# A change to a kernel

A Trainium2 kernel in raw Bass. Each change is traced through the code before it is run; then its result is given, and at the end why.

## The inputs

The reference program's inputs, by name, type and shape:

~~~text
x: float32 [64, 32, 512]
itok_B_0_15: int32 [64]
itok_B_6_15: int32 [64]
itok_Bx16_0_63: int32 [64, 16]
itok_B_207_1644: int32 [64]
L0_cond_weights: float32 [16, 32, 32]
L1_cond_base_weight: float32 [512, 512]
L1_cond_base_bias: float32 [512]
L1_cond_lora_A_w: float32 [32, 16, 512]
L1_cond_lora_B_w: float32 [32, 512, 16]
L2_cond_Wq: float32 [4096, 512]
L2_cond_Wk: float32 [1024, 512]
L2_cond_Wv: float32 [1024, 512]
L2_cond_Wo: float32 [512, 4096]
L2_cond_q_norm_w: float32 [128]
L2_cond_k_norm_w: float32 [128]
L2_cond_k_cache: float32 [64, 32, 8, 128]
L2_cond_v_cache: float32 [64, 32, 8, 128]
L3_cond_weights: float32 [16, 32, 32]
~~~

## The kernel

This version passes the check below. Parts that the changes do not touch are left out, as marked.

~~~python
from contextlib import ExitStack
import concourse.bass as bass
import numpy as np
from concourse import mybir
F32 = mybir.dt.float32
F32R = mybir.dt.float32r
I32 = mybir.dt.int32
ALU = mybir.AluOpType
ACT = mybir.ActivationFunctionType
B, C, T = 64, 32, 512
D, HQ, HK = 128, 32, 8
REP = HQ // HK
PAGES, PSIZE, NPP = 64, 32, 16
L = NPP * PSIZE
RANK, LORAS = 16, 32
CONDS = 16
P = 128
BT = P // C
# ... lines 19 to 25 stand in the diff
NU = B * HK
# ... lines 27 to 34 stand in the diff
TWO_PI = 2.0 * np.pi
C1 = 6.28125
C2 = float(np.float32(1.93500518798828125e-3))
# ... lines 38 to 40 left out
def ge(eng, sem, val):
    if not isinstance(val, int) or val > 0:
        eng.wait_ge(sem, val)
def build(nc, x, cond_row, id_row, bt_row, idx_pages, seq_tok, seq_all, w0, w3, wb, bias,
# ... lines 45 to 47 left out
    with ctx:
        def sb(name, shape, dt=F32):
            return ctx.enter_context(nc.sbuf_tensor(name, shape, dt))
        def rounded(name, region_at, offset, n):
            return nc.alloc_sbuf_tensor_at(name, [P, n], F32R, offset=region_at + 4 * offset)
# ... lines 53 to 70 stand in the diff
            at[0] += n
            assert at[0] <= 2 * KV
# ... lines 73 to 79 left out
        a4 = [inK(BT * HC * RANK).rearrange("p (c n) -> p c n", c=HC) for _ in range(4)]
        b4 = [inK(T) for _ in range(4)]
        hT = [inK(P) for _ in range(4)]
        w0_sb = inK(CONDS * C).rearrange("p (k d) -> p k d", k=CONDS)
        la_sb = inK(LORAS * HC * RANK).rearrange("p (k n) -> p k n", k=LORAS)
        CSZ = 27 * T
        atC = -(-nc.sbuf_base // 32) * 32
        regC = sb("regC", [P, CSZ])
        at[0] = 0
        def inC(n):
            at[0] += n
            assert at[0] <= CSZ
            return regC[:, at[0] - n:at[0]]
        def parts(name, n):
            at[0] += n
            assert at[0] <= CSZ
            return rounded(name, atC, at[0] - n, n)[:, :]
# ... lines 97 to 104 left out
        st_sb = [inC(T) for _ in range(2)]
        sq_sb = inC(T)
        qn_sb = qr_sb[0].rearrange("p (k d) -> p k d", k=4)[:, 0:2, :]
        hmask = qr_sb[0][0:BT * RANK, 2 * P:3 * P]
# ... lines 109 to 120 stand in the diff
        ident = sb("ident", [P, P])
        iota = sb("iota", [P, L])
        rowc = sb("rowc", [P, 1])
        seqt = sb("seqt", [P, NT], I32)
        pos = sb("pos", [P, NT])
# ... lines 126 to 138 stand in the diff
        epsc = sb("epsc", [P, 1])
        nmx = sb("nmx", [P, 4])
        rs = sb("rs", [P, 4])
        rinv = sb("rinv", [P, 4])
        hold = sb("hold", [P, 4])
        S = [ctx.enter_context(nc.psum_tensor(f"S{i}", [P, 1024], F32)) for i in range(2)]
        bank4 = [ctx.enter_context(nc.psum_tensor(f"bank{i}", [P, 512], F32)) for i in range(4, 8)]
        bank = [S[0][:, 0:512], S[0][:, 512:1024], S[1][:, 0:512], S[1][:, 512:1024]] + [b[:, :] for b in bank4]
        pTA, pTB, oP, yP = bank[4:8]
        S0 = 512 - 9 * PSIZE
        scores = [S[i][:, S0:S0 + KW] for i in range(2)]
# ... lines 150 to 156 stand in the diff
        s_hmm, s_hT, s_mm1, s_x2 = sem("s_hmm"), sem("s_hT"), sem("s_mm1"), sem("s_x2")
# ... lines 158 to 164 stand in the diff
        s_vp, s_vc = sem("s_vp"), sem("s_vc")
        s_vst = [sem(f"s_vst{i}") for i in range(2)]
# ... lines 167 to 181 stand in the diff
        block = ctx.enter_context(nc.Block())
        @block.sync
        def _(sp):
            SP = [mybir.EngineType.SP]
            for dst, src in ((seqt[:], seq_tok), (invf, invf_c), (rowc[:], row_c), (qn_sb[:, 0, :], qn), (qn_sb[:, 1, :], kn)):
                sp.dma_start(dst, src).then_inc(s_rope_in, 16)
# ... lines 188 to 195 left out
            def load_tile(i, j):
                sp.dma_start(x_sb[j], x[bass.ds(i * 4 + j, 1)].rearrange("a p n -> p (a n)")).then_inc(s_xin[j], 16)
                _, rows = nc.values_load_multi_w_load_instructions(
# ... lines 199 to 210 left out
                    sp.wait_ge(s_mm1, i * 4 - 3 + j)
                    load_tile(i, j)
# ... lines 213 to 219 stand in the diff
            def load_pages(b, par):
                _, pages = nc.values_load_multi_w_load_instructions(
                    btab[0:1, bass.ds(b * NPP, NPP)], engines=SP, min_val=0, max_val=PAGES - 1)
                for n in range(NPP):
                    sp.dma_start(k_sb[par][:, n, :, :].rearrange("p h t -> p (h t)"),
                                 kT_cache[bass.ds(pages[n], 1)].rearrange("a p n -> p (a n)")).then_inc(s_k[par], 16)
            def load_own(b, par):
                sp.dma_start(k_sb[par][:, NPP, :, :].rearrange("p h t -> p (h t)"),
                             qkT_d[bass.ds(b, 1), :, HK:QKB, :].rearrange("a p e n -> p (a e n)")).then_inc(s_k[par], 16)
# ... lines 229 to 235 stand in the diff
            load_pages(0, 0)
            def store_qk(e, t):
                sp.wait_ge(s_qT, e * NT + t + 1)
                sp.dma_start(qkT_d[t * BT:(t + 1) * BT, :, bass.ds(e, 1), :].rearrange("b p a n -> p b (a n)"),
                             st_sb[t % 2].rearrange("p (b n) -> p b n", b=BT)).then_inc(s_qst[t % 2], 16)
            with sp.Fori(0, (QKB - 2) // 2) as ee:
                for k in range(2):
                    e = ee * 2 + k
                    for t in range(NT):
                        store_qk(e, t)
                        if t == NT - LAG:
                            sp.dma_start(w_raw[k],
                                         wqk[bass.ds(e + 2, 1)].rearrange("a p c n -> p (a c n)")).then_inc(s_w, 16)
            with sp.Fori(QKB - 2, QKB) as e:
                for t in range(NT):
                    store_qk(e, t)
            for j in range(2):
# ... lines 253 to 286 stand in the diff
            PL = [mybir.EngineType.Pool]
            pool.wait_ge(s_small, SMALL)
            pool.wait_ge(s_wts, 2 * WTS)
            def pick(i, j):
                ge(pool, s_hmm, i * 4 - 3 + j)
                _, rows = nc.values_load_multi_w_load_instructions(
                    ids[0:1, bass.ds(i * 16 + 4 * j, BT)], engines=PL, min_val=0, max_val=LORAS - 1)
                for b in range(BT):
                    nc.gpsimd.tensor_copy(a4[j][:, :, b * RANK:(b + 1) * RANK],
                                          la_sb[:, bass.ds(rows[b], 1), :].rearrange("p a (c r) -> p (a c) r", c=HC))\
                        .then_inc(s_pick[j], 1)
            for j in range(4):
                pick(0, j)
            with pool.Fori(1, NT // 4) as i:
                for j in range(4):
                    pick(i, j)
# ... lines 303 to 322 stand in the diff
                qv = qr_sb[t % 4].rearrange("p (h d) -> p h d", h=4)
                for lo, hi in ((0, HD), (HD, 0)):
                    nc.gpsimd.tensor_tensor(qv[:, :, lo:lo + HD], t1_sb[t % 2][:, :, lo:lo + HD],
                                            t2_sb[t % 2][:, :, hi:hi + HD], ALU.add).then_inc(s_qr, 1)
            for t in range(NT):
                add_halves(0, t)
            with pool.Fori(1, QKB) as e:
# ... lines 330 to 351 stand in the diff
                _, cs = nc.values_load_multi_w_load_instructions(
                    cond[0:1, bass.ds(tile * BT, BT)], engines=[mybir.EngineType.Activation], min_val=0, max_val=CONDS - 1)
                for b in range(BT):
                    at = slice(b * C, (b + 1) * C)
                    nc.scalar.copy(dst[at, at], table[at, bass.ds(cs[b], 1), :].rearrange("p a d -> p (a d)")).then_inc(done, 1)
            def tile1a(i, last):
                for j in range(4):
                    act.wait_ge(s_tx1, i * 4 + j + 1)
                    nc.scalar.copy(x1T_sb[j], bank[4 + j]).then_inc(s_x1T, 1)
                    if not last:
                        pick(bd0[j], w0_sb, i * 4 + (4 + j), s_pick0[j])
                for j in range(4):
                    act.wait_ge(s_tx2, i * 4 + j + 1)
                    nc.scalar.copy(x2T_hi[:, :, bass.ds((i * 4 + j) * P, P)],
                                   bank[4 + j].rearrange("p (c n) -> p c n", c=HC)).then_inc(s_x2T, 1)
# ... lines 367 to 373 stand in the diff
                if c == 0:
                    act.wait_ge(s_w, 16 * block + 16)
                at = slice(c * T, (c + 1) * T)
                nc.scalar.copy(w_hi[k][:, at], w_raw[k][:, at]).then_inc(s_whi, 1)
# ... lines 378 to 430 left out
            def split_k(n, u, pair):
                b, h = u // HK % 2, u % HK
# ... lines 433 to 462 stand in the diff
                exps(u, u)
# ... lines 464 to 469 stand in the diff
                for u in range(ROT):
# ... lines 471 to 477 stand in the diff
            def link(ins):
                chain[0] += 1
                ins.then_inc(s_dve, 1)
                dve.wait_ge(s_dve, chain[0])
            def tile1a(i):
                for j in range(4):
                    dve.wait_ge(s_mm0, i * 4 + j + 1)
                    nc.vector.tensor_tensor(x1_sb[j], bank[j], x_sb[j], ALU.add).then_inc(s_x1, 1)
# ... lines 486 to 494 left out
            def x2_low(i):
                for j in range(4):
                    at = bass.ds((i * 4 + j) * P, P)
                    dve.wait_ge(s_x2T, i * 4 + j + 1)
                    nc.vector.tensor_tensor(x2T_lo[:, :, at], bank[4 + j].rearrange("p (c n) -> p c n", c=HC),
                                            x2T_hi[:, :, at].bitcast(F32), ALU.subtract).then_inc(s_x2lo, 1)
            def split_w(block, k, c):
                dve.wait_ge(s_whi, block * HC + (c + 1))
                at = slice(c * T, (c + 1) * T)
                nc.vector.tensor_tensor(w_lo[k][:, at], w_raw[k][:, at], w_hi[k][:, at].bitcast(F32), ALU.subtract)\
                    .then_inc(s_wlo, 1)
# ... lines 506 to 512 stand in the diff
            for k in range(2):
                for c in range(HC):
# ... lines 515 to 534 left out
            for c in range(HC):
                split_w(VB, 0, c)
# ... lines 537 to 543 stand in the diff
                for half, sign in ((0, 1.0), (HD, -1.0)):
                    w = qn_sb[:, k, half:half + HD].unsqueeze(1).to_broadcast([P, NT, HD])
                    nc.vector.tensor_tensor(tabs[:, 2 * k, :, half:half + HD], cos3, w, ALU.mult)
                    last = nc.vector.scalar_tensor_tensor(out=tabs[:, 2 * k + 1, :, half:half + HD], in0=sin3, scalar=sign,
# ... lines 548 to 550 left out
            def rotate(e, t, k):
# ... lines 552 to 556 left out
                for m, dst in ((0, t1_sb), (1, t2_sb)):
                    for h in range(4):
                        last = nc.vector.scalar_tensor_tensor(
# ... lines 560 to 574 left out
            def make_mask(b, par):
                nc.vector.tensor_scalar(mask[par][:, 0:L], iota[:], seqf[:, bass.ds(b, 1)], NEG, ALU.is_ge, ALU.mult)\
                    .then_inc(s_mask, 1)
            def split_k(n, u):
# ... lines 579 to 587 stand in the diff
                    dve.wait_ge(s_mask, b + 1)
# ... lines 589 to 636 stand in the diff
                for u in range(ROT):
                    step(g + 1, u, g)
# ... lines 639 to 645 stand in the diff
                for c in range(4):
                    last = nc.tensor.transpose(dst[:, c * P:(c + 1) * P], src[:, c * P:(c + 1) * P], ident[:])
                return last
            def tile1a(i):
# ... lines 650 to 658 left out
                for j in range(4):
                    pe.wait_ge(s_x1T, i * 4 + j + 1)
                    pe.wait_ge(s_pick[j], i * 4 + 4)
                    for c in range(HC):
                        last = nc.tensor.matmul(bank[4 + j][0:BT * RANK, 0:P], a4[j][:, c, :],
# ... lines 664 to 710 left out
            pe.wait_ge(s_vc, VB * NT)
# ... lines 712 to 715 left out
                block_qk(ee * 2 + 1, 1, False)
                block_qk(ee * 2 + 2, 0, False)
# ... lines 718 to 723 stand in the diff
                    for at in halves:
# ... lines 725 to 778 stand in the diff
                for u in range(ROT, UG):
                    step(g, u, None)
                for u in range(ROT):
# ... lines 782 to 790 stand in the diff
    import concourse.bacc as bacc
# ... lines 792 to 798 left out
    arrays = {
# ... lines 800 to 806 left out
        "w0": np.tile(np.asarray(L0_cond_weights).transpose(1, 0, 2), (BT, 1, 1)),
        "w3": np.tile(np.asarray(L3_cond_weights).transpose(1, 0, 2), (BT, 1, 1)),
        "wb": np.asarray(L1_cond_base_weight).reshape(T, HC, P).transpose(2, 1, 0),
        "bias": np.asarray(L1_cond_base_bias).reshape(1, T),
        "lora_a": lora_a,
# ... lines 812 to 818 stand in the diff
        "v_cache": np.asarray(L2_cond_v_cache).reshape(PAGES * PSIZE, HK * D),
        "ident_c": np.eye(P, dtype=np.float32),
        "iota_c": np.tile(np.arange(L, dtype=np.float32), (P, 1)),
        "row_c": (np.arange(P) % C).astype(np.float32).reshape(P, 1),
        "invf_c": np.tile((1.0 / 10000.0 ** (np.arange(0, D, 2) / D)).astype(np.float32), (P, 1)),
# ... lines 824 to 832 left out
~~~

## The check

Each version is built for the chip and then run in the instruction-level simulator with its race detector on. The run must end, and the outputs must be finite and agree with the reference within bounds. A version can fail by a data race, a semaphore race, a deadlock, NaN or inf, wrong values, a read of memory that it has not written, or a refusal by the build. The simulator fills memory that was never written with NaN and refuses most reads of bytes that still belong to an earlier tile. The race detector takes semaphore waits and drains, with what follows from them, as order. Queue order serves between TensorE's matmuls and transposes, except in the row-tile case below; on another engine it does not order a compute instruction's write after an earlier compute instruction's read, whatever the distance. It also counts as data races, when nothing orders them, two engines on one PSUM bank and 32-partition quadrant, reads included; two matmuls from different row tiles of one tiling mode into one bank and quadrant; and two Pool instructions in which different Q7 cores both read or both write the same 16 partitions, the cores being counted from each operand's start partition. A wait on an engine's compute instruction covers its earlier compute instructions. Most reads of SBUF or PSUM bytes last written under another tensor's name are refused, padding included.

## Change 1, to the kernel above

~~~diff
--- before.py
+++ after.py
@@ -19,7 +19,6 @@
 NT = B // BT
 HC = T // P
 KW = (NPP + 1) * PSIZE
-PW = 5 * P
 QKB = HQ // 4 + HK // 4
 VB = HK // 4
 UG = BT * HK
@@ -27,8 +26,10 @@
 SPLIT_AT = 5
 SPLIT_LAG = 4
 LAG = 3
-ROT = 9
-WO_HEADS = [0, 5, 5, 5, 5, 5, 5, 2]
+ROT = 24
+H2 = HQ // 2
+WO_AT = {UG - 2: 0, UG - 1: 2, 0: 4, 1: 6, 2: 8, 3: 11, 4: 14, 5: H2}
+WO_SPLIT = 8
 SCALE = 1.0 / float(np.sqrt(D))
 EPS = 1e-6
 NEG = -1e30
@@ -53,18 +54,27 @@
         def sem(name):
             return ctx.enter_context(nc.semaphore(name))
         qkT_d = nc.dram_tensor("qkT_d", (B, D, QKB, P), F32, kind="Internal").ap()
-        v_d = nc.dram_tensor("v_d", (NT * P, HK * D), F32, kind="Internal").ap()
+        v_d = nc.dram_tensor("v_d", (REP, NT * P, VB, D), F32, kind="Internal").ap()
+        oT_d = nc.dram_tensor("oT_d", (NT, D, BT, T), F32, kind="Internal").ap()
         x2_d = nc.dram_tensor("x2_d", (NT, P, T), F32, kind="Internal").ap()
         atA = -(-nc.sbuf_base // 32) * 32
         regA = sb("regA", [P, HQ * T])
         x2T_hi, x2T_lo = (rounded(f"x2T_{part}", atA, i * HC * NT * P, HC * NT * P)[:, :].rearrange("p (c n) -> p c n", c=HC)
                           for i, part in enumerate(("hi", "lo")))
-        wo_sb = regA[:, :].rearrange("p (h n) -> p h n", h=HQ)
-        KSZ, VSZ = (NPP + 1) * HK * PSIZE, 5 * HK * D
-        KV = KSZ + VSZ
+        WSZ = H2 * T
+        wo_hi, wo_lo = (rounded(f"wo_{part}", atA, i * WSZ, WSZ)[:, :] for i, part in enumerate(("hi", "lo")))
+        wo_raw = regA[:, WSZ:2 * WSZ]
+        KSZ, VSZ, OSZ = (NPP + 1) * HK * PSIZE, 4 * HK * D, VB * D
+        KV = KSZ + VSZ + OSZ
+        atK = -(-nc.sbuf_base // 32) * 32
         regK = sb("regK", [P, 2 * KV])
         k_sb = [regK[:, i * KV:i * KV + KSZ].rearrange("p (s h t) -> p s h t", s=NPP + 1, h=HK) for i in range(2)]
-        v_sb = [regK[:, i * KV + KSZ:(i + 1) * KV].rearrange("p (k n) -> p k n", k=5) for i in range(2)]
+        v_sb = [regK[:, i * KV + KSZ:i * KV + KSZ + VSZ].rearrange("p (k n) -> p k n", k=4) for i in range(2)]
+        vo_sb = [regK[:, i * KV + KSZ + VSZ:(i + 1) * KV] for i in range(2)]
+        wo3_raw = regK[:, 0:WSZ]
+        wo3_lo = rounded("wo3_lo", atK, 0, WSZ)[:, :]
+        o3_raw = [regK[:, KV + i * H2 * P:KV + (i + 1) * H2 * P] for i in range(2)]
+        o3_parts = [rounded(f"o3_{part}", atK, KV + (2 + i) * H2 * P, H2 * P)[:, :] for i, part in enumerate(("hi", "lo"))]
         tabs = regK[:, KV:KV + 4 * NT * D].rearrange("p (k t d) -> p k t d", k=4, t=NT)
         at = [0]
         def inK(n):
@@ -109,12 +119,17 @@
         invf, seqi = qr_sb[0][:, 3 * P:3 * P + D // 2], qr_sb[0][:, 3 * P + D // 2:4 * P].bitcast(I32)
         idxi = qr_sb[1][:, 0:B * 4].bitcast(I32)
         at[0] = 0
-        oT = inC(HQ * P).rearrange("p (h n) -> p h n", h=HQ)
-        p_sb = [inC(PW) for _ in range(4)]
-        pT_sb = [inC(PW) for _ in range(2)]
+        oT_hi, oT_lo = (parts(f"oT_{part}", H2 * P) for part in ("hi", "lo"))
+        o3_hi, o3_lo = ((x, y) for x, y in zip((oT_hi, oT_lo), o3_parts))
+        p_sb = [inC(KW) for _ in range(4)]
+        po_sb = [inC(P) for _ in range(2)]
+        pT_sb = [inC(L) for _ in range(2)]
+        pTo_sb = inC(P)
+        ones = inC(P)
+        o_st = inC(T)
         x2r = inC(T)
-        x3_sb = inC(T)
         q_sb = [inC(HK * P) for _ in range(2)]
+        xy = [o_st, x2r]
         k_hi, k_lo, q_hi, q_lo = ([parts(f"{name}{i}", n) for i in range(2)]
                                   for name, n in (("k_hi", KW), ("k_lo", KW), ("q_hi", P), ("q_lo", P)))
         mask = [sb(f"mask{i}", [P, KW]) for i in range(2)]
@@ -126,13 +141,13 @@
         seqf = sb("seqf", [P, B])
         HD = D // 2
         ang, turns, red = (regK[:, KV + (i + 4) * NT * HD:KV + (i + 5) * NT * HD] for i in range(3))
-        idx_all = sb("idx_all", [P, B * 4], I32)
+        idx_all = sb("idx_all", [P, (B + 1) * 4], I32)
         idx = [sb(f"idx{i}", [P, 4], I32) for i in range(4)]
         cond = sb("cond", [1, B], I32)
         ids = sb("ids", [1, B], I32)
         btab = sb("btab", [1, B * NPP], I32)
         w3_sb = sb("w3_sb", [P, CONDS, C])
-        bd3 = sb("bd3", [P, P])
+        bd3 = [pT_sb[i][:, 0:P] for i in range(2)]
         ss = sb("ss", [P, 4, 4])
         sd = sb("sd", [P, 4, 4])
         rstd = sb("rstd", [P, 4, 4])
@@ -150,7 +165,7 @@
         s_small, s_rope_in = sem("s_small"), sem("s_rope_in")
         s_wts = sem("s_wts")
         s_xin = [sem(f"s_xin{j}") for j in range(4)]
-        s_ones, s_zero = sem("s_ones"), sem("s_zero")
+        s_ones, s_zero, s_zero3 = sem("s_ones"), sem("s_zero"), sem("s_zero3")
         s_pick = [sem(f"s_pick{j}") for j in range(4)]
         s_pick0 = [sem(f"s_pick0{j}") for j in range(4)]
         s_mm0, s_x1, s_tx1, s_x1T = sem("s_mm0"), sem("s_x1"), sem("s_tx1"), sem("s_x1T")
@@ -158,7 +173,7 @@
         s_tx2, s_x2T = sem("s_tx2"), sem("s_x2T")
         s_x2st = [sem(f"s_x2st{j}") for j in range(4)]
         s_ang, s_sin, s_tab, s_dve = sem("s_ang"), sem("s_sin"), sem("s_tab"), sem("s_dve")
-        s_vz, s_pad, s_idx0 = sem("s_vz"), sem("s_pad"), sem("s_idx0")
+        s_idx0 = sem("s_idx0")
         s_w, s_whi, s_wlo = sem("s_w"), sem("s_whi"), sem("s_wlo")
         s_x2lo = sem("s_x2lo")
         s_khi, s_klo = sem("s_khi"), sem("s_klo")
@@ -167,15 +182,22 @@
         s_pj, s_ss, s_sd, s_rstd = sem("s_pj"), sem("s_ss"), sem("s_sd"), sem("s_rstd")
         s_rot, s_qr, s_tq, s_qT = sem("s_rot"), sem("s_qr"), sem("s_tq"), sem("s_qT")
         s_qst = [sem(f"s_qst{i}") for i in range(2)]
-        s_wo_in, s_idx = sem("s_wo_in"), sem("s_idx")
+        s_wo_in, s_wohi, s_wolo = sem("s_wo_in"), sem("s_wohi"), sem("s_wolo")
+        s_idx = sem("s_idx")
         s_k = [sem(f"s_k{i}") for i in range(2)]
         s_v = [sem(f"s_v{i}") for i in range(2)]
         s_vs = [sem(f"s_vs{i}") for i in range(2)]
-        s_mask, s_qk, s_mx, s_exp = sem("s_mask"), sem("s_qk"), sem("s_mx"), sem("s_exp")
-        s_ri, s_p, s_ta, s_tb = sem("s_ri"), sem("s_p"), sem("s_ta"), sem("s_tb")
-        s_evA, s_evB, s_pv, s_oev = sem("s_evA"), sem("s_evB"), sem("s_pv"), sem("s_oev")
-        s_wo, s_x3, s_bd3, s_l3 = sem("s_wo"), sem("s_x3"), sem("s_bd3"), sem("s_l3")
-        s_out, s_outst, s_x2r = sem("s_out"), sem("s_outst"), sem("s_x2r")
+        s_qhi, s_qp = sem("s_qhi"), sem("s_qp")
+        s_mask, s_qk, s_mx, s_exp, s_ri, s_p = (sem(f"s_{x}") for x in ("mask", "qk", "mx", "exp", "ri", "p"))
+        s_ta, s_tb, s_evA, s_evB = sem("s_ta"), sem("s_tb"), sem("s_evA"), sem("s_evB")
+        s_pv, s_po = sem("s_pv"), sem("s_po")
+        s_ohi, s_oev, s_ost, s_ostst = sem("s_ohi"), sem("s_oev"), sem("s_ost"), sem("s_ostst")
+        s_wo, s_x2r, s_x2y, s_x2yst = sem("s_wo"), sem("s_x2r"), sem("s_x2y"), sem("s_x2yst")
+        s_o3 = [sem(f"s_o3{i}") for i in range(2)]
+        s_xy = [sem(f"s_xy{i}") for i in range(2)]
+        s_o3hi, s_o3lo, s_wo3, s_x3 = sem("s_o3hi"), sem("s_o3lo"), sem("s_wo3"), sem("s_x3")
+        s_bd3 = [sem(f"s_bd3{i}") for i in range(2)]
+        s_l3, s_out, s_outst = sem("s_l3"), sem("s_out"), sem("s_outst")
         SMALL = 16 * 8
         WTS = 16 * 4
         KLOAD = 16 * (NPP + 2)
@@ -213,7 +235,8 @@
             for j in range(VB):
                 for t in range(NT):
                     sp.wait_ge(s_vc, j * NT + t + 1)
-                    sp.dma_start(v_d[t * P:(t + 1) * P, j * T:(j + 1) * T], st_sb[t % 2]).then_inc(s_vst[t % 2], 16)
+                    sp.dma_start(v_d[:, t * P:(t + 1) * P, j, :].rearrange("r p d -> p r d"),
+                                 st_sb[t % 2].rearrange("p (r d) -> p r d", r=REP)).then_inc(s_vst[t % 2], 16)
                 sp.wait_ge(s_vp, (j + 1) * NT)
                 sp.wait_ge(s_w, 16 * (2 + j))
                 sp.dma_start(w_raw[j], wqk[j].rearrange("p c n -> p (c n)")).then_inc(s_w, 16)
@@ -229,7 +252,9 @@
                 sp.dma_start(q_sb[par][:, :],
                              qkT_d[bass.ds(b, 1), :, 0:HK, :].rearrange("a p e n -> p (a e n)")).then_inc(s_k[par], 16)
             def load_own_v(b, par):
-                sp.dma_start(v_sb[par][0:C, 4, :], v_d[bass.ds(b * C, C), :]).then_inc(s_vs[par], 16)
+                for r in range(REP):
+                    sp.dma_start(vo_sb[par][r * C:(r + 1) * C, :],
+                                 v_d[r, bass.ds(b * C, C), :, :].rearrange("p j d -> p (j d)")).then_inc(s_vs[par], 16)
             sp.wait_ge(s_x2T, NT)
             for j in range(4):
                 sp.wait_ge(s_x2st[j], 16 * (NT // 4))
@@ -253,34 +278,63 @@
                 sp.wait_ge(s_qst[j], 16 * QKB * NT // 2)
                 sp.wait_ge(s_vst[j], 16 * VB * NT // 2)
             load_own(0, 0)
-            sp.wait_ge(s_vz, 1)
             load_own_v(0, 0)
             load_pages(1, 1)
             load_own(1, 1)
-            sp.wait_ge(s_vz, 2)
             load_own_v(1, 1)
-            for h in range(4):
-                sp.dma_start(wo_sb[:, h * 8:(h + 1) * 8, :], wo[:, h * 8:(h + 1) * 8, :]).then_inc(s_wo_in, 16)
+            sp.dma_start(wo_raw, wo[0]).then_inc(s_wo_in, 16)
             def group(g, first, last):
-                for k in range(2 if last else 4):
-                    b = g * 4 + (k + 2)
-                    par = k % 2
-                    sp.wait_ge(s_klo, g * UG + HK * (k + 1))
-                    load_pages(b, par)
-                    load_own(b, par)
-                    sp.wait_ge(s_pv, g * UG + HK * (k + 1))
-                    load_own_v(b, par)
-                    if k == 1 and not first:
-                        sp.wait_ge(s_out, g)
-                        sp.dma_start(out[bass.ds(g - 1, 1)].rearrange("a p n -> p (a n)"), x3_sb).then_inc(s_outst, 16)
-                ge(sp, s_outst, g * 16)
-                sp.dma_start(x2r, x2_d[bass.ds(g, 1)].rearrange("a p n -> p (a n)")).then_inc(s_x2r, 16)
+                for k in range(BT):
+                    b = g * BT + (k + 2)
+                    if not (last and k >= 2):
+                        sp.wait_ge(s_klo, g * UG + HK * (k + 1))
+                        load_pages(b, k % 2)
+                        sp.wait_ge(s_qp, g * UG + HK * (k + 1))
+                        load_own(b, k % 2)
+                        sp.wait_ge(s_po, g * (2 * BT) + 2 * (k + 1))
+                        load_own_v(b, k % 2)
+                    sp.wait_ge(s_ost, g * BT + (k + 1))
+                    sp.dma_start(oT_d[bass.ds(g, 1), :, k, :].rearrange("a p n -> p (a n)"), o_st).then_inc(s_ostst, 16)
+                    if last and k == 2:
+                        sp.wait_ge(s_klo, NU - HK)
+                        sp.wait_ge(s_po, NU // 4 - 2)
+                        sp.dma_start(wo3_raw, wo[1]).then_inc(s_wo_in, 16)
+                    if k == 0 and not first:
+                        sp.wait_ge(s_x2y, g)
+                        sp.dma_start(x2_d[bass.ds(g - 1, 1)].rearrange("a p n -> p (a n)"), x2r).then_inc(s_x2yst, 16)
+                    if k == 1:
+                        ge(sp, s_x2yst, g * 16)
+                        sp.dma_start(x2r, x2_d[bass.ds(g, 1)].rearrange("a p n -> p (a n)")).then_inc(s_x2r, 16)
             group(0, True, False)
             with sp.Fori(1, NT - 1) as g:
                 group(g, False, False)
             group(NT - 1, False, True)
-            sp.wait_ge(s_out, NT)
-            sp.dma_start(out[NT - 1], x3_sb).then_inc(s_outst, 16)
+            sp.wait_ge(s_klo, NU)
+            sp.wait_ge(s_po, NU // 4)
+            sp.wait_ge(s_ostst, 16 * B)
+            def load_o(g, i):
+                sp.dma_start(o3_raw[i], oT_d[bass.ds(g, 1)].rearrange("a p b n -> p (a b n)")).then_inc(s_o3[i], 16)
+            def load_xy(g, i):
+                sp.dma_start(xy[i], x2_d[bass.ds(g, 1)].rearrange("a p n -> p (a n)")).then_inc(s_xy[i], 16)
+            def store_out(g, i):
+                sp.wait_ge(s_out, g + 1)
+                sp.dma_start(out[bass.ds(g, 1)].rearrange("a p n -> p (a n)"), xy[i]).then_inc(s_outst, 16)
+            for i in range(2):
+                load_o(i, i)
+            sp.wait_ge(s_x2y, NT)
+            sp.dma_start(x2_d[NT - 1], x2r).then_inc(s_x2yst, 16)
+            sp.wait_ge(s_x2yst, 16 * NT)
+            for i in range(2):
+                load_xy(i, i)
+            with sp.Fori(0, NT // 2 - 1) as gg:
+                for i in range(2):
+                    sp.wait_ge(s_o3lo, gg * 2 + (i + 1))
+                    load_o(gg * 2 + (i + 2), i)
+                    store_out(gg * 2 + i, i)
+                    sp.wait_ge(s_outst, gg * 32 + (16 * i + 16))
+                    load_xy(gg * 2 + (i + 2), i)
+            for i in range(2):
+                store_out(NT - 2 + i, i)
             sp.wait_ge(s_outst, 16 * NT)
         @block.gpsimd
         def _(pool):
@@ -303,20 +357,19 @@
             pool.wait_ge(s_x2T, NT)
             for j in range(4):
                 pool.wait_ge(s_x2st[j], 16 * (NT // 4))
-            nc.gpsimd.memset(v_sb[0][:, 4, :], 0.0).then_inc(s_vz, 1)
             def next_idx(b, k):
                 nc.gpsimd.tensor_copy(idx[k][:], idx_all[:, bass.ds(b * 4, 4)]).then_inc(s_idx, 1)
-            def gather_v(k, par):
-                for m in range(4):
-                    nc.gpsimd.indirect_dma_start(
-                        out=v_sb[par][:, m, :], out_offset=None, in_=v_cache,
-                        in_offset=bass.IndirectOffsetOnAxis(ap=idx[k][:, m:m + 1], axis=0)).then_inc(s_v[par], 16)
+            def gather_v(k, par, m):
+                nc.gpsimd.indirect_dma_start(
+                    out=v_sb[par][:, m, :], out_offset=None, in_=v_cache,
+                    in_offset=bass.IndirectOffsetOnAxis(ap=idx[k][:, m:m + 1], axis=0)).then_inc(s_v[par], 16)
             pool.wait_ge(s_idx0, 1)
             next_idx(0, 0)
             next_idx(1, 1)
             next_idx(2, 2)
             pool.wait_ge(s_idx, 2)
-            gather_v(0, 0)
+            for m in range(4):
+                gather_v(0, 0, m)
             def add_halves(e, t):
                 pool.wait_ge(s_rot, e * NT + t + 1)
                 ge(pool, s_tq, e * NT + t - 3)
@@ -330,22 +383,46 @@
                 for t in range(NT):
                     add_halves(e, t)
             pool.wait_ge(s_tq, QKB * NT)
-            for i in range(4):
-                nc.gpsimd.memset(p_sb[i][:, KW:PW], 0.0).then_inc(s_pad, 1)
-            nc.gpsimd.memset(v_sb[1][:, 4, :], 0.0).then_inc(s_vz, 1)
-            gather_v(1, 1)
-            def group(g, last):
-                for k in range(2 if last else 4):
-                    b = g * 4 + (k + 2)
-                    pool.wait_ge(s_idx, b + 1)
-                    pool.wait_ge(s_pv, g * UG + HK * (k + 1))
-                    if not (last and k == 1):
+            nc.gpsimd.memset(ones, 1.0).then_inc(s_ones, 1)
+            pool.wait_ge(s_ones, 5)
+            for m in range(4):
+                gather_v(1, 1, m)
+            def split_q(n, u, pair):
+                b, h = u // HK % 2, u % HK
+                if h == 0:
+                    pool.wait_ge(s_k[b], pair * KLOAD + KLOAD)
+                ge(pool, s_qk, n - 1)
+                q = q_sb[b][:, h * P:(h + 1) * P]
+                nc.gpsimd.tensor_tensor(q_hi[u % 2], q, ones, ALU.mult).then_inc(s_qhi, 1)
+                pool.wait_ge(s_qhi, n + 1)
+                nc.gpsimd.tensor_tensor(q_lo[u % 2], q, q_hi[u % 2].bitcast(F32), ALU.subtract).then_inc(s_qp, 1)
+            def step(g, u):
+                n = g * UG + u
+                fixed = isinstance(n, int)
+                if not (fixed and n + 4 >= NU):
+                    split_q(n + 4, u + 4, g * 2 + (u + 4) // (2 * HK))
+                k, m = (u - 10) // HK, (u - 10) % HK
+                if m < 4 and not (fixed and not 2 <= g * BT + k + 2 < B):
+                    if m == 0:
+                        b = g * BT + (k + 2)
+                        pool.wait_ge(s_idx, b + 1)
+                        pool.wait_ge(s_po, g * (2 * BT) + 2 * (k + 1))
                         next_idx(b + 1, (k + 3) % 4)
-                    gather_v((k + 2) % 4, k % 2)
-            group(0, False)
-            with pool.Fori(1, NT - 1) as g:
-                group(g, False)
-            group(NT - 1, True)
+                    gather_v((k + 2) % 4, k % 2, m)
+            for u in range(4):
+                split_q(u, u, 0)
+            for u in range(ROT):
+                step(0, u)
+            with pool.Fori(0, NT - 1) as g:
+                for u in range(ROT, UG):
+                    step(g, u)
+                for u in range(ROT):
+                    step(g + 1, u)
+            for u in range(ROT, UG):
+                step(NT - 1, u)
+            pool.wait_ge(s_po, NU // 4)
+            for i in range(2):
+                nc.gpsimd.memset(bd3[i], 0.0).then_inc(s_zero3, 1)
         @block.scalar
         def _(act):
             def pick(dst, table, tile, done):
@@ -367,7 +444,7 @@
                     act.dma_start(x2_d[bass.ds(i * 4 + j, 1)].rearrange("a p n -> p (a n)"), x2_sb[j]).then_inc(s_x2st[j], 16)
             act.wait_ge(s_small, SMALL)
             act.wait_ge(s_wts, 2 * WTS)
-            act.wait_ge(s_zero, 5)
+            act.wait_ge(s_zero, 4)
             for j in range(4):
                 pick(bd0[j], w0_sb, j, s_pick0[j])
             def split_w(block, k, c):
@@ -433,30 +510,41 @@
                 if h == 0:
                     act.wait_ge(s_k[b], pair * KLOAD + KLOAD)
                 ge(act, s_qk, n - 1)
-                nc.scalar.copy(k_hi[u % 2].rearrange("p (s t) -> p s t", t=PSIZE), k_sb[b][:, :, h, :])
-                nc.scalar.copy(q_hi[u % 2], q_sb[b][:, h * P:(h + 1) * P]).then_inc(s_khi, 1)
+                nc.scalar.copy(k_hi[u % 2].rearrange("p (s t) -> p s t", t=PSIZE), k_sb[b][:, :, h, :]).then_inc(s_khi, 1)
             def exps(n, u):
                 act.wait_ge(s_mx, n + 1)
-                nc.scalar.activation(p_sb[u % 4][:, 0:KW], p_sb[u % 4][:, 0:KW], ACT.Exp, bias=nmx[:, u % 4:u % 4 + 1],
+                p = p_sb[u % 4]
+                nc.scalar.activation(p, p, ACT.Exp, bias=nmx[:, u % 4:u % 4 + 1],
                                      scale=-1.0, accum_out=rs[:, u % 4:u % 4 + 1]).then_inc(s_exp, 1)
-            def out_head(n, u):
-                act.wait_ge(s_pv, n + 1)
-                b, h = u // HK % BT, u % HK
-                nc.scalar.copy(oT[:, h * REP:(h + 1) * REP, b * C:(b + 1) * C],
-                               oP[:, 0:P].rearrange("p (r s) -> p r s", r=REP)).then_inc(s_oev, 1)
+            def out_heads(g, u):
+                q = (u - 5) // 4
+                act.wait_ge(s_po, g * HK + (q + 1))
+                if q % 2 == 0:
+                    if q == 0:
+                        ge(act, s_wo, g)
+                    b = q // 2
+                    nc.scalar.copy(oT_hi.rearrange("p (r n) -> p r n", n=P)[:, :, b * C:(b + 1) * C],
+                                   oP.rearrange("p (r s) -> p r s", s=C)).then_inc(s_ohi, 1)
+                else:
+                    ge(act, s_ostst, g * (16 * BT) + 16 * (q // 2))
+                    nc.scalar.copy(o_st, oP).then_inc(s_ost, 1)
+            def split_wo(half, h, raw):
+                if h == 0:
+                    act.wait_ge(s_wo_in, 16 * half + 16)
+                at = slice(h * T, (h + 1) * T)
+                nc.scalar.copy(wo_hi[:, at], raw[:, at]).then_inc(s_wohi, 1)
             def step(g, u):
                 n = g * UG + u
-                if not (isinstance(n, int) and n + 4 >= NU):
+                fixed = isinstance(n, int)
+                if not (fixed and n + 4 >= NU):
                     split_k(n + 4, u + 4, g * 2 + (u + 4) // (2 * HK))
                 act.wait_ge(s_ta, n + 1)
                 ge(act, s_pv, n - 1)
-                nc.scalar.copy(pT_sb[u % 2][:, 0:4 * P], pTA).then_inc(s_evA, 1)
-                if not (isinstance(n, int) and n + 2 >= NU):
+                nc.scalar.copy(pT_sb[u % 2], pTA).then_inc(s_evA, 1)
+                if not (fixed and n + 2 >= NU):
                     exps(n + 2, u + 2)
-                if not (isinstance(n, int) and n == 0):
-                    out_head(n - 1, (u - 1) % UG)
-                if u == ROT + 1:
-                    pick(bd3, w3_sb, g, s_bd3)
+                if u % 4 == 1 and not (fixed and n == 1):
+                    out_heads(g, u)
             for u in range(2):
                 split_k(u, u, 0)
             for u in range(2):
@@ -464,6 +552,8 @@
                 split_k(u + 2, u + 2, 0)
             for u in range(ROT):
                 step(0, u)
+                if 0 <= u - WO_SPLIT < H2:
+                    split_wo(0, u - WO_SPLIT, wo_raw)
             with act.Fori(0, NT - 1) as g:
                 for u in range(ROT, UG):
                     step(g, u)
@@ -471,7 +561,23 @@
                     step(g + 1, u)
             for u in range(ROT, UG):
                 step(NT - 1, u)
-            out_head(NU - 1, UG - 1)
+            out_heads(NT - 1, UG + 1)
+            def high(g, i):
+                act.wait_ge(s_o3[i], (g - i) * 8 + 16)
+                ge(act, s_wo3, g - 1)
+                nc.scalar.copy(o3_hi[i].rearrange("p (r b s) -> p b r s", b=BT, s=C),
+                               o3_raw[i].rearrange("p (b r s) -> p b r s", b=BT, s=C)).then_inc(s_o3hi, 1)
+                ge(act, s_l3, g - 1)
+                pick(bd3[i], w3_sb, g, s_bd3[i])
+            act.wait_ge(s_wo, NT)
+            act.wait_ge(s_zero3, 2)
+            high(0, 0)
+            for h in range(H2):
+                split_wo(1, h, wo3_raw)
+            high(1, 1)
+            with act.Fori(1, NT // 2) as gg:
+                for i in range(2):
+                    high(gg * 2 + i, i)
         @block.vector
         def _(dve):
             chain = [0]
@@ -506,7 +612,6 @@
             for j in range(4):
                 nc.vector.memset(bd0[j], 0.0).then_inc(s_zero, 1)
                 nc.vector.memset(hT[j][BT * RANK:BT * RANK + 1, :], 1.0).then_inc(s_ones, 1)
-            nc.vector.memset(bd3[:], 0.0).then_inc(s_zero, 1)
             dve.wait_ge(s_small, SMALL)
             tile1a(0)
             x2_low(0)
@@ -537,7 +642,8 @@
             for i in range(2):
                 nc.vector.memset(mask[i][:, L:KW], 0.0)
             nc.vector.tensor_copy(seqf[:], seqi)
-            nc.vector.tensor_scalar(idx_all[:], idxi, float(PSIZE), rowc[:], ALU.mult, ALU.add).then_inc(s_idx0, 1)
+            nc.vector.memset(idx_all[:, B * 4:], 0.0)
+            nc.vector.tensor_scalar(idx_all[:, 0:B * 4], idxi, float(PSIZE), rowc[:], ALU.mult, ALU.add).then_inc(s_idx0, 1)
             dve.wait_ge(s_sin, 2)
             sin3, cos3 = (trig[k].rearrange("p (t f) -> p t f", t=NT) for k in range(2))
             for k in range(2):
@@ -579,9 +685,7 @@
                 b, h = u // HK % 2, u % HK
                 dve.wait_ge(s_khi, n + 1)
                 nc.vector.tensor_tensor(k_lo[u % 2].rearrange("p (s t) -> p s t", t=PSIZE), k_sb[b][:, :, h, :],
-                                        k_hi[u % 2].rearrange("p (s t) -> p s t", t=PSIZE).bitcast(F32), ALU.subtract)
-                nc.vector.tensor_tensor(q_lo[u % 2], q_sb[b][:, h * P:(h + 1) * P], q_hi[u % 2].bitcast(F32),
-                                        ALU.subtract)\
+                                        k_hi[u % 2].rearrange("p (s t) -> p s t", t=PSIZE).bitcast(F32), ALU.subtract)\
                     .then_inc(s_klo, 1)
             def masked_max(n, u, b):
                 if u % HK == 0:
@@ -589,48 +693,63 @@
                 dve.wait_ge(s_qk, n + 1)
                 nc.vector.memset(hold[:, u % 4:u % 4 + 1], 0.0)
                 nc.vector.tensor_tensor_reduce(
-                    out=p_sb[u % 4][:, 0:KW], in0=scores[u % 2], in1=mask[u // HK % 2][:], scale=-SCALE, scalar=3e38,
+                    out=p_sb[u % 4], in0=scores[u % 2], in1=mask[u // HK % 2][:], scale=-SCALE, scalar=3e38,
                     op0=ALU.add, op1=ALU.min, accum_out=nmx[:, u % 4:u % 4 + 1]).then_inc(s_mx, 1)
-            def normalise(n, u):
+            def inverse(n, u):
                 dve.wait_ge(s_exp, n + 1)
                 nc.vector.reciprocal(rinv[:, u % 4:u % 4 + 1], rs[:, u % 4:u % 4 + 1]).then_inc(s_ri, 1)
+            def normalise(n, u):
                 dve.wait_ge(s_ri, n + 1)
-                nc.vector.tensor_scalar(p_sb[u % 4][:, 0:KW], p_sb[u % 4][:, 0:KW], rinv[:, u % 4:u % 4 + 1], None, ALU.mult)\
-                    .then_inc(s_p, 1)
+                p, j = p_sb[u % 4], u % 4
+                nc.vector.tensor_scalar(po_sb[u // 4 % 2][:, j * C:(j + 1) * C], p[:, L:KW], rinv[:, j:j + 1], None, ALU.mult)
+                nc.vector.tensor_scalar(p[:, 0:L], p[:, 0:L], rinv[:, j:j + 1], None, ALU.mult).then_inc(s_p, 1)
+            def out_low(g, b):
+                dve.wait_ge(s_ohi, g * BT + (b + 1))
+                at = slice(b * C, (b + 1) * C)
+                nc.vector.tensor_tensor(oT_lo.rearrange("p (r n) -> p r n", n=P)[:, :, at], oP.rearrange("p (r s) -> p r s", s=C),
+                                        oT_hi.rearrange("p (r n) -> p r n", n=P)[:, :, at].bitcast(F32), ALU.subtract)\
+                    .then_inc(s_oev, 1)
             def residual(g):
                 dve.wait_ge(s_wo, g + 1)
                 dve.wait_ge(s_x2r, g * 16 + 16)
-                nc.vector.tensor_tensor(x3_sb, yP, x2r, ALU.add).then_inc(s_x3, 1)
-            def finish(g):
-                dve.wait_ge(s_l3, g + 1)
-                nc.vector.tensor_tensor(x3_sb, yP, x3_sb, ALU.add).then_inc(s_out, 1)
+                nc.vector.tensor_tensor(x2r, yP, x2r, ALU.add).then_inc(s_x2y, 1)
+            def split_wo(half, h, lo, raw):
+                dve.wait_ge(s_wohi, half * H2 + h + 1)
+                at = slice(h * T, (h + 1) * T)
+                nc.vector.tensor_tensor(lo[:, at], raw[:, at], wo_hi[:, at].bitcast(F32), ALU.subtract).then_inc(s_wolo, 1)
             def step(g, u, before):
                 n = g * UG + u
-                last = isinstance(n, int)
-                if u % HK == 3 and not (last and n + HK >= NU):
+                fixed = isinstance(n, int)
+                if u % HK == 3 and not (fixed and n + HK >= NU):
                     make_mask(g * BT + (u // HK + 1), (u // HK + 1) % 2)
-                if not (last and n + 2 >= NU):
+                if not (fixed and n + 1 >= NU):
+                    inverse(n + 1, u + 1)
+                if not (fixed and n + 2 >= NU):
                     masked_max(n + 2, u + 2, g * BT + (u + 2) // HK)
-                dve.wait_ge(s_tb, n + 1)
-                ge(dve, s_pv, n - 1)
-                nc.vector.tensor_copy(pT_sb[u % 2][:, 4 * P:PW], pTB[:, 0:P]).then_inc(s_evB, 1)
-                if not (last and n + 1 >= NU):
+                if u % 4 == 3:
+                    dve.wait_ge(s_tb, g * HK + (u // 4 + 1))
+                    ge(dve, s_po, g * HK + u // 4)
+                    nc.vector.tensor_copy(pTo_sb, pTB[:, 0:P]).then_inc(s_evB, 1)
+                if not (fixed and n + 1 >= NU):
                     normalise(n + 1, u + 1)
-                if not (last and n + 4 >= NU):
+                if not (fixed and n + 4 >= NU):
                     split_k(n + 4, u + 4)
-                if before is not None and u == ROT - 2:
+                if u % HK == 5:
+                    out_low(g, u // HK)
+                if before is not None and u == 6:
                     residual(before)
-                if before is not None and u == ROT - 1:
-                    finish(before)
             make_mask(0, 0)
             for u in range(2):
                 split_k(u, u)
             for u in range(2):
                 masked_max(u, u, 0)
                 split_k(u + 2, u + 2)
+            inverse(0, 0)
             normalise(0, 0)
             for u in range(ROT):
                 step(0, u, None)
+                if 0 <= u - WO_SPLIT < H2:
+                    split_wo(0, u - WO_SPLIT, wo_lo, wo_raw)
             with dve.Fori(0, NT - 1) as g:
                 for u in range(ROT, UG):
                     step(g, u, None)
@@ -639,7 +758,32 @@
             for u in range(ROT, UG):
                 step(NT - 1, u, None)
             residual(NT - 1)
-            finish(NT - 1)
+            def low(g, i):
+                dve.wait_ge(s_o3hi, g + 1)
+                nc.vector.tensor_tensor(o3_lo[i].rearrange("p (r b s) -> p b r s", b=BT, s=C),
+                                        o3_raw[i].rearrange("p (b r s) -> p b r s", b=BT, s=C),
+                                        o3_hi[i].rearrange("p (r b s) -> p b r s", b=BT, s=C).bitcast(F32), ALU.subtract)\
+                    .then_inc(s_o3lo, 1)
+            def residual3(g, i):
+                dve.wait_ge(s_wo3, g + 1)
+                dve.wait_ge(s_xy[i], (g - i) * 8 + 16)
+                nc.vector.tensor_tensor(xy[i], bank[i], xy[i], ALU.add).then_inc(s_x3, 1)
+            def finish(g, i):
+                dve.wait_ge(s_l3, g + 1)
+                nc.vector.tensor_tensor(xy[i], bank[2 + i], xy[i], ALU.add).then_inc(s_out, 1)
+            low(0, 0)
+            for h in range(H2):
+                split_wo(1, h, wo3_lo, wo3_raw)
+            low(1, 1)
+            residual3(0, 0)
+            with dve.Fori(0, NT // 2 - 1) as gg:
+                for i in range(2):
+                    low(gg * 2 + (i + 2), i)
+                    residual3(gg * 2 + (i + 1), 1 - i)
+                    finish(gg * 2 + i, i)
+            residual3(NT - 1, 1)
+            for i in range(2):
+                finish(NT - 2 + i, i)
         @block.tensor
         def _(pe):
             def transposes(dst, src):
@@ -718,6 +862,7 @@
             block_qk(QKB - 1, 1, True)
             def score(n, u):
                 pe.wait_ge(s_klo, n + 1)
+                pe.wait_ge(s_qp, n + 1)
                 ge(pe, s_mx, n - 1)
                 halves = (slice(0, 9 * PSIZE), slice(9 * PSIZE, KW))
                 for m, (q, k) in enumerate(((q_hi, k_hi), (q_hi, k_lo), (q_lo, k_hi))):
@@ -725,54 +870,67 @@
                         last = nc.tensor.matmul(scores[u % 2][:, at], q[u % 2], k[u % 2][:, at],
                                                 start=(m == 0), stop=(m == 2))
                 last.then_inc(s_qk, 1)
-            def turn_p(n, u):
+            def turn_p(g, u):
+                n = g * UG + u
                 pe.wait_ge(s_p, n + 1)
                 ge(pe, s_evA, n)
                 transposes(pTA, p_sb[u % 4]).then_inc(s_ta, 1)
-                ge(pe, s_evB, n)
-                nc.tensor.transpose(pTB[:, 0:P], p_sb[u % 4][:, 4 * P:PW], ident[:]).then_inc(s_tb, 1)
-            def values(n, u, pair):
-                b, h = u // HK % 2, u % HK
-                if h == 0:
+                if u % 4 == 3:
+                    ge(pe, s_evB, g * HK + u // 4)
+                    nc.tensor.transpose(pTB[:, 0:P], po_sb[u // 4 % 2], ident[:]).then_inc(s_tb, 1)
+            def values(g, u):
+                n = g * UG + u
+                b, j = u // HK % 2, u % 4
+                if u % HK == 0:
+                    pair = g * 2 + u // (2 * HK)
                     pe.wait_ge(s_v[b], pair * 64 + 64)
-                    pe.wait_ge(s_vs[b], pair * 16 + 16)
+                    ge(pe, s_ost, g * BT + u // HK)
+                elif j == 0:
+                    pe.wait_ge(s_oev, g * BT + (u // HK + 1))
                 pe.wait_ge(s_evA, n + 1)
-                pe.wait_ge(s_evB, n + 1)
-                ge(pe, s_oev, n)
-                for m in range(5):
-                    last = nc.tensor.matmul(oP[:, 0:P], v_sb[b][:, m, h * D:(h + 1) * D], pT_sb[u % 2][:, m * P:(m + 1) * P],
-                                            start=(m == 0), stop=(m == 4))
+                for m in range(4):
+                    last = nc.tensor.matmul(oP[:, j * P:(j + 1) * P], v_sb[b][:, m, u % HK * D:(u % HK + 1) * D],
+                                            pT_sb[u % 2][:, m * P:(m + 1) * P],
+                                            start=(j == 0 and m == 0), stop=False)
                 last.then_inc(s_pv, 1)
+                if j == 3:
+                    if u % HK == 3:
+                        pe.wait_ge(s_vs[b], (g * 2 + u // (2 * HK)) * 64 + 64)
+                    pe.wait_ge(s_evB, g * HK + (u // 4 + 1))
+                    at = u // 4 % 2 * D
+                    for r in range(4):
+                        rows = slice(r * C, (r + 1) * C)
+                        last = nc.tensor.matmul(oP[:, r * P:(r + 1) * P], vo_sb[b][rows, at:at + D], pTo_sb[rows, :],
+                                                start=False, stop=(r == 3))
+                    last.then_inc(s_po, 1)
+            def split_product(dst, o, w, h, first, last):
+                rows, cols = slice(h * P, (h + 1) * P), slice(h * T, (h + 1) * T)
+                for m, (a, c) in enumerate(((0, 0), (0, 1), (1, 0))):
+                    done = nc.tensor.matmul(dst, o[a][:, rows], w[c][:, cols], start=(first and m == 0), stop=(last and m == 2))
+                return done
             def out_proj(g, h0, h1):
                 if h0 == 0:
-                    pe.wait_ge(s_oev, g * UG + UG)
-                    pe.wait_ge(s_wo_in, 64)
+                    pe.wait_ge(s_oev, g * BT + BT)
+                    pe.wait_ge(s_wolo, H2)
                 for h in range(h0, h1):
-                    last = nc.tensor.matmul(yP, oT[:, h, :], wo_sb[:, h, :], start=(h == 0), stop=(h == HQ - 1))
-                if h1 == HQ:
+                    last = split_product(yP, (oT_hi, oT_lo), (wo_hi, wo_lo), h, h == 0, h == H2 - 1)
+                if h1 == H2:
                     last.then_inc(s_wo, 1)
-            def mix3(g):
-                pe.wait_ge(s_x3, g + 1)
-                pe.wait_ge(s_bd3, g * BT + BT)
-                nc.tensor.matmul(yP, bd3[:], x3_sb, start=True, stop=True).then_inc(s_l3, 1)
             def step(g, u, before):
                 n = g * UG + u
                 fixed = isinstance(n, int)
                 if not (fixed and n + 2 >= NU):
                     score(n + 2, u + 2)
-                turn_p(n, u)
-                if before is not None and u < len(WO_HEADS):
-                    h0 = sum(WO_HEADS[:u])
-                    if WO_HEADS[u]:
-                        out_proj(before, h0, h0 + WO_HEADS[u])
-                if before is not None and u == ROT - 1:
-                    mix3(before)
-                if not (fixed and n == 0):
-                    m = (u - 1) % UG
-                    values(n - 1, m, g * 2 + m // (2 * HK) if u else g * 2 - 1)
+                turn_p(g, u)
+                of = g if u >= UG - 2 else before
+                if u in WO_AT and WO_AT[u] < H2 and of is not None:
+                    out_proj(of, WO_AT[u], WO_AT[(u + 1) % UG])
+                if u > 0:
+                    values(g, u - 1)
+                elif not (fixed and n == 0):
+                    values(g - 1, UG - 1)
             score(0, 0)
             score(1, 1)
-            pe.wait_ge(s_pad, 4)
             for u in range(ROT):
                 step(0, u, None)
             with pe.Fori(0, NT - 1) as g:
@@ -782,9 +940,28 @@
                     step(g + 1, u, g)
             for u in range(ROT, UG):
                 step(NT - 1, u, None)
-            values(NU - 1, UG - 1, 2 * NT - 1)
-            out_proj(NT - 1, 0, HQ)
-            mix3(NT - 1)
+            values(NT - 1, UG - 1)
+            out_proj(NT - 1, WO_AT[0], H2)
+            def out_proj3(g, i, first):
+                pe.wait_ge(s_o3lo, g + 1)
+                ge(pe, s_x3, g - 1)
+                for h in range(H2):
+                    if first:
+                        pe.wait_ge(s_wolo, H2 + h + 1)
+                    last = split_product(bank[i], (o3_hi[i], o3_lo[i]), (wo_hi, wo3_lo), h, h == 0, h == H2 - 1)
+                last.then_inc(s_wo3, 1)
+            def mix3(g, i):
+                pe.wait_ge(s_x3, g + 1)
+                pe.wait_ge(s_bd3[i], (g - i) * 2 + BT)
+                nc.tensor.matmul(bank[2 + i], bd3[i], xy[i], start=True, stop=True).then_inc(s_l3, 1)
+            out_proj3(0, 0, True)
+            out_proj3(1, 1, False)
+            mix3(0, 0)
+            with pe.Fori(1, NT // 2) as gg:
+                for i in range(2):
+                    out_proj3(gg * 2 + i, i, False)
+                    mix3(gg * 2 + (i - 1), 1 - i)
+            mix3(NT - 1, 1)
 def kernel(x, itok_B_0_15, itok_B_6_15, itok_Bx16_0_63, itok_B_207_1644, L0_cond_weights, L1_cond_base_weight,
            L1_cond_base_bias, L1_cond_lora_A_w, L1_cond_lora_B_w, L2_cond_Wq, L2_cond_Wk, L2_cond_Wv, L2_cond_Wo,
            L2_cond_q_norm_w, L2_cond_k_norm_w, L2_cond_k_cache, L2_cond_v_cache, L3_cond_weights):
@@ -812,7 +989,7 @@
         "lora_b": np.asarray(L1_cond_lora_B_w).transpose(0, 2, 1),
         "wqk": np.concatenate([blocks(L2_cond_Wq, HK), blocks(L2_cond_Wk, HK // 4)]),
         "wv": blocks(L2_cond_Wv, VB),
-        "wo": np.asarray(L2_cond_Wo).reshape(T, HQ, D).transpose(2, 1, 0),
+        "wo": np.asarray(L2_cond_Wo).reshape(T, 2, H2, D).transpose(1, 3, 2, 0).reshape(2, D, H2 * T),
         "qn": np.repeat(np.asarray(L2_cond_q_norm_w).reshape(1, D), P, axis=0),
         "kn": np.repeat(np.asarray(L2_cond_k_norm_w).reshape(1, D), P, axis=0),
         "kT_cache": np.asarray(L2_cond_k_cache).transpose(0, 3, 2, 1).reshape(PAGES, D, HK * PSIZE),
~~~

### Trace

1. The hunks in order.
- `PW` goes; `ROT = 24`, `H2 = 16`, `WO_AT`, `WO_SPLIT`.
- `v_d` becomes (4, 2048, 2, 128); new `oT_d`; `wo_hi`/`wo_lo`/`wo_raw` in regA; regK gains `vo_sb`, `wo3_raw`, `wo3_lo`, `o3_raw`, `o3_parts`; v_sb drops its fifth slab.
- regC relaid: `oT_hi/lo`, `p_sb`, `po_sb`, `pT_sb`, `pTo_sb`, `ones`, `o_st`, `xy`.
- `idx_all` grows by 4 columns; `bd3` aliases `pT_sb`.
- Semaphores: `s_vz`, `s_pad` go; many new ones.
- SP: new `v_d` store, four-DMA `load_own_v`, new `group`, tail loop.
- Pool: memsets go; `ones`, `split_q`, per-step gathers, `bd3` memsets.
- ACT: `s_zero` 4, `out_heads`, `split_wo`, `high`.
- DVE: `inverse` split from `normalise`, `out_low`, `split_wo`, tail.
- PE: `values` groups four heads in oP, own-value matmuls on `rows`, `split_product`, `out_proj3`, `mix3(g, i)`.
- Host: `wo` in two halves.

2. Space. regC: oT 2×2048 = 4096; p_sb 4×544 = 2176; po 256; pT 1024; pTo 128; ones 128; o_st 512; x2r 512; q_sb 2048; k parts 4×544 = 2176; q parts 512. Sum 13568 ≤ 27×512 = 13824. KV = 4352+4096+256 = 8704, down from 9472. `wo3_raw` 8192 ≤ 8704; `o3_raw` and `o3_parts` span 8704 to 8704+4×2048 = 16896 ≤ 17408. `tabs` ends at 8704+8192 = 16896. The sum of the `inK` tiles cannot be formed; lines 73 to 79 are left out.

3. An earlier phase: `ang, turns, red` sit at KV+(i+4)·1024, so 12800 to 15872, inside `tabs`, with offsets relative to KV unchanged. `tabs` starts where k_sb[1] starts; `load_pages(1, 1)` follows the `s_qst` waits. Parity 0 data ends at 8704, so `load_pages(0, 0)` and `gather_v(0, 0, m)` stay below it. `s_zero` now gets four increments and ACT waits for 4.

4. `s_ones`. DVE gives four increments from the hT memsets; Pool's memset gives the fifth, after `s_tq` reaches QKB·NT, and `pool.wait_ge(s_ones, 5)` needs all five. The earlier consumer of the first four is left out. `ones` lies at regC 7680 to 7808; whether `s_tq` covers the earlier tenant depends on lines 97 to 104, left out.

5. `split_q`. First four: n = 0, 1 wait only `s_k[0]` ≥ KLOAD; n = 2 waits `s_qk` ≥ 1, which frees q_hi[0] after score 0. PE `score(0)` needs `s_qp` ≥ 1 and `s_klo` ≥ 1; both come without PE. The q_lo read of q_hi is closed by `pool.wait_ge(s_qhi, n + 1)`. All operands start at partition 0. SP reloads q_sb[b] after `s_qp` ≥ 8(k+1), and the k slab after `s_klo`; DVE's `split_k` waits `s_khi`, so ACT's read is covered too.

6. Pool gathers. At g = 0, u = 0, 1: k = -2, m = 6, 7, no gather. u = 2..5: k = -1, b = 1, skipped when fixed at g = 0. u = 10: k = 0, b = 2, waits `s_idx` ≥ 3 and `s_po` ≥ 2, the two own-value groups of batch 0. In the loop `step(g + 1, 2)` gathers batch 4(g+1)+1 after `s_po` ≥ 8(g+1). For g+1 = 15, u = 18: b = 63, `next_idx(64, 0)` reads columns 256 to 259, written by the new DVE memset; the following `tensor_scalar` carries `s_idx0` and covers it. u = 26 of the last group has b = 64, skipped. `idx[k]` rewrite: slot (k+3)%4 last fed batch b-3, whose gather PE waited on through `s_v` before `s_po`.

7. `s_vs`: four DMAs, 64 per batch; PE waits pair·64+64. The next load on that parity waits `s_po`, which follows PE's wait, so no two batches fill one count.

8. Normalise and `po_sb`. `inverse(n+1)` writes rinv slot j; the previous reader is `normalise(n-3)` on the same engine. Order comes through `s_exp` ≥ n+2: ACT issued that exps in step n-1 after `s_ta` ≥ n, which followed `s_p` ≥ n. Covered. `po_sb[u//4%2]` is rewritten 5 units after its transpose at unit m (u%4 = 3); DVE waited `s_tb` in step m before. The read of `p[:, L:KW]` before `masked_max` of unit n+4: DVE waits `s_qk` ≥ n+5; PE issues score n+4 in step n+2, after `turn_p` n+1 waited `s_p`. Covered.

9. oP readers. ACT copies oP after `s_po`, increments `s_ohi`; DVE `out_low` reads after `s_ohi`, so the two never share the bank. PE restarts oP at j = 0 after `s_oev` (second group) or `s_ost` (new batch). Example g = 0: `values(0, 4)` in step 5 waits `s_oev` ≥ 1; ACT step 5 gives `s_ohi` 1 after `s_po` 1 from PE step 4; DVE step 5 gives `s_oev`. No cycle: ACT step 5 needs `s_ta` ≥ 6, issued by PE before `values`.

10. PSUM flags in `values`. `start=(j == 0 and m == 0)` clears the bits of the bank; later j find clear bits in disjoint columns and overwrite at m = 0. The Trainium skill page "PSUM — Partial Sum Buffer" gives this as a working idiom.

11. The own-value matmuls. For r = 0..3:
`rows = slice(r * C, (r + 1) * C)`
`nc.tensor.matmul(oP[:, r * P:(r + 1) * P], vo_sb[b][rows, at:at + D], pTo_sb[rows, :], start=False, ...)`.
Both operands start at partitions 0, 32, 64, 96 with K = 32. The Trainium skill page "TensorE: Matmul & The Clock Gate" says the row tile follows the operands' start partition and that such row tiles run concurrently. So these are four row tiles of one mode. Outputs: columns 0:128, 128:256, 256:384, 384:512 of oP = bank[6], M = 128, all four quadrants. One bank, same quadrants. Is any wait between them? The loop holds none; only the last carries `.then_inc(s_po, 1)`. Queue order on TensorE does not serve across row tiles, and disjoint columns do not help, since the conflict is per bank and quadrant. This is a race, first met at `values(0, 3)` in PE `step(0, 4)`, on every schedule.

12. Layout of those operands: `v_d[r, token, j, :]` holds head 4j+r; `vo_sb` rows r·32 hold head r tokens, `at` picks j; `pTo_sb` row block j holds head j's own probabilities. Consistent.

13. Later places, briefly. `out_proj(g, 0, 2)` at u = 30 waits `s_oev` ≥ 4g+4, given in DVE step 29. `oT_hi` is rewritten at u = 5 after `s_wo` ≥ g, given in PE step 4. `split_wo` writes `wo_lo` in place over `wo_raw` after `s_wohi`. yP restart at u = 30 follows `residual` at DVE u = 6 through `s_p`. Tail: `high` waits `s_o3[i]` (g-i)·8+16, `mix3` waits `s_bd3[i]` (g-i)·2+4; both match. All of this comes after step 11.

14. Weighing. The counts traced close and the printed space sums fit. No refusal by the build follows from the printed lines. The four row-tile matmuls into bank[6] are unordered and certain, and come in the first group of four heads, before any tail code. The forecast is a PSUM bank data race between row tiles.

Verdict before the run: it fails with a data race (chance of passing: 4 in 100).

### Result

The version failed with a data race.

~~~text
PsumBankConflict: PSUM bank conflict (core 0): PE WRITE(bank6) and the earlier PE WRITE(bank6) both use PSUM bank 6, partitions 0-31, and nothing orders them: the earlier instruction is PE instruction #3312 and engine PE is only synchronized with PE instructions through #3293. PSUM collision: two Tensor Engine matmuls from different row tiles (stationary operands at SBUF partitions 0 and 32, tiling mode 32x128) write the same PSUM bank quadrant (partitions 0-127 and 0-127) without ordering. The PE array runs different row tiles of one tiling mode concurrently; on trn2 this is NRT error 1004 (PSUM_COLLISION) at 4 or more fp32 columns per matmul and silently wrong sums at 1-2 columns.
Prior Instruction I-13304 :  PE Matmult wait:S[s_evB]>=1 out=[dt.float32@bank6_set:[[512, 128], [1, 128]]] in=[dt.float32@regC_set+7552:[[13824, 32], [1, 128]], dt.float32@regK_set+8448:[[17408, 32], [1, 128]]] start_tensor_calc=False stop_tensor_calc=False tile_size=(32, 128) tile_position=(0, 0) 
Current Instruction I-13305 :  PE Matmult out=[dt.float32@bank6_set+128:[[512, 128], [1, 128]]] in=[dt.float32@regC_set+449920:[[13824, 32], [1, 128]], dt.float32@regK_set+565504:[[17408, 32], [1, 128]]] start_tensor_calc=False stop_tensor_calc=False tile_size=(32, 128) tile_position=(32, 0) 
~~~

## Trying a fix

Step 11 found this. The message's row tiles 0 and 32 are r = 0 and r = 1 of `values(0, 3)`, writing bank6 from column 0 and column 128; only r = 0 carries a wait, `s_evB`. A repair that keeps the four row tiles in one bank must order all three neighbouring pairs; r = 3 already reaches the next group through `s_po` and `s_oev` or `s_ost`.

~~~diff
--- before.py
+++ after.py
@@ -191,5 +191,5 @@
         s_mask, s_qk, s_mx, s_exp, s_ri, s_p = (sem(f"s_{x}") for x in ("mask", "qk", "mx", "exp", "ri", "p"))
         s_ta, s_tb, s_evA, s_evB = sem("s_ta"), sem("s_tb"), sem("s_evA"), sem("s_evB")
-        s_pv, s_po = sem("s_pv"), sem("s_po")
+        s_pv, s_po, s_row = sem("s_pv"), sem("s_po"), sem("s_row")
         s_ohi, s_oev, s_ost, s_ostst = sem("s_ohi"), sem("s_oev"), sem("s_ost"), sem("s_ostst")
         s_wo, s_x2r, s_x2y, s_x2yst = sem("s_wo"), sem("s_x2r"), sem("s_x2y"), sem("s_x2yst")
@@ -901,7 +901,9 @@
                     for r in range(4):
                         rows = slice(r * C, (r + 1) * C)
+                        if r > 0:
+                            pe.wait_ge(s_row, g * (3 * HK) + (u // 4 * 3 + r))
                         last = nc.tensor.matmul(oP[:, r * P:(r + 1) * P], vo_sb[b][rows, at:at + D], pTo_sb[rows, :],
                                                 start=False, stop=(r == 3))
-                    last.then_inc(s_po, 1)
+                        last.then_inc(s_po if r == 3 else s_row, 1)
             def split_product(dst, o, w, h, first, last):
                 rows, cols = slice(h * P, (h + 1) * P), slice(h * T, (h + 1) * T)
~~~

Each of r = 1, 2, 3 waits for its forerunner's completion. A group of four heads adds 3 to `s_row`, so group g·8 + u // 4 starts at g·24 + 3·(u // 4), and the wait adds r; `s_po` still rises once per group. No space changes. The new waits need only earlier PE work, so no cycle arises. The remaining risk is a second fault in the new main loop or tail, whose printed waits and counts close on a recount. Chance of passing: 77 in 100.

The patched version passed the check.

The run confirms that ordering the three neighbouring pairs is enough, and that the new loop and tail hold no second fault that this check finds; the patched version was not run on a chip. The patch cures the fault: each row tile starts only after its forerunner has completed. It gives up the overlap of the four row tiles, and keeps the grouping of four heads in `oP`. The printed code shows no other place with row tiles that share a bank.

## Why change 1 failed

The rule stands in the message and in the Trainium skill page "PSUM — Partial Sum Buffer": different row tiles of one tiling mode may not use one bank and quadrant at once, and software must synchronise them. Before the change, `values` ran the own-token slab as one full-height matmul per head, with the unused rows zeroed by Pool's memsets, so within `values` only full-array matmuls wrote bank 6.

A chip would be harmed: at 128 columns per matmul the page gives error 1004 (not run here).

The trace in hindsight. Step 11 decided it, with the right cause, bank and first occurrence. The printed offsets confirm the sizes in step 2: `pTo_sb` at 7552, `vo_sb[0]` at 4352 + 4096 = 8448, row lengths 13824 and 17408.

Steps 2 and 4 left doubts on left-out lines. The build ran, so the `inK` sum fits. The patched version leaves `ones` at 7680 to 7808 behind the same `s_tq` wait, and the simulator raised nothing there.

To carry over. When a change slices matmul operands to blocks of fewer partitions that start in different row groups, check which PSUM bank and quadrants each output uses: these are row tiles, queue order does not order those of one tiling mode, and in one bank and quadrant even disjoint columns of theirs collide.
